# A change to a kernel

A Trainium2 kernel in Tile for eight cores. Each change is traced through the code before it is run; then its result is given, and at the end why.

## The inputs

From the reference program:

~~~python
kernel_name = 'mk_xattn_ffn_d1_seqx_r4_a4951e'
~~~

The reference program's inputs, by name, type and shape, before any split over the cores:

~~~text
x: bfloat16 [32, 112, 512]
ctx_512: bfloat16 [32, 375, 128]
L0_xattn_Wq: bfloat16 [512, 512]
L0_xattn_Wkv_expand: bfloat16 [1024, 128]
L0_xattn_Wout: bfloat16 [512, 512]
L0_ffn_gate_w: bfloat16 [8, 512]
L0_ffn_expert_fc1: bfloat16 [8, 352, 512]
L0_ffn_expert_fc2: bfloat16 [8, 352, 512]
L0_ffn_expert_proj: bfloat16 [8, 512, 352]
L0_ffn_shared_fc1: bfloat16 [1408, 512]
L0_ffn_shared_fc2: bfloat16 [1408, 512]
L0_ffn_shared_proj: bfloat16 [512, 1408]
L0_ffn_shared_gate_w: bfloat16 [1, 512]
~~~

## The kernel

This version passes the check below.

~~~python
import contextlib
import math
import concourse.bass as bass
from concourse import mybir
from concourse.libnrt import PhysicalAddress, get_dma_mask_from_physical, logical_to_physical_core_id
BF = mybir.dt.bfloat16
F32 = mybir.dt.float32
U32 = mybir.dt.uint32
ACT = mybir.ActivationFunctionType
ALU = mybir.AluOpType
AX = mybir.AxisListType
CAP = 160
FULL = 448
REST = 96
NB = 4
S = 112
D8 = ("core_a", "core_b", "hbm")
def input_shard_spec():
    return {
        "x": (D8, None, None),
        "ctx_512": (D8, None, None),
        "L0_ffn_expert_fc1": (D8, None, None),
        "L0_ffn_expert_fc2": (D8, None, None),
        "L0_ffn_expert_proj": (None, D8, None),
        "L0_ffn_shared_fc1": (D8, None),
        "L0_ffn_shared_fc2": (D8, None),
        "L0_ffn_shared_proj": (D8, None),
    }
def kernel(tc, ins, outs):
    nc = tc.nc
    x, ctx = ins["x"], ins["ctx_512"]
    Wq, Wkv, Wout = ins["L0_xattn_Wq"], ins["L0_xattn_Wkv_expand"], ins["L0_xattn_Wout"]
    gw, sgw = ins["L0_ffn_gate_w"], ins["L0_ffn_shared_gate_w"]
    ef1, ef2, ep = ins["L0_ffn_expert_fc1"], ins["L0_ffn_expert_fc2"], ins["L0_ffn_expert_proj"]
    sf1, sf2, sp = ins["L0_ffn_shared_fc1"], ins["L0_ffn_shared_fc2"], ins["L0_ffn_shared_proj"]
    out = outs[0]
    xs_d = nc.dram_tensor("xs_d", [8 * FULL, 512], BF)
    o_d = nc.dram_tensor("o_d", [8 * FULL, 512], BF)
    cnt = [0]
    def evac(o, i):
        cnt[0] += 1
        if cnt[0] % 2:
            nc.scalar.copy(o, i)
        else:
            nc.vector.tensor_copy(o, i)
    with (
        tc.sbuf_pool(name="const", bufs=1) as cp,
        tc.sbuf_pool(name="wts", bufs=1) as wp,
        tc.psum_pool(name="ps", bufs=8) as pp,
        contextlib.ExitStack() as stack,
    ):
        def mmtile(shape, dt=F32):
            return pp.tile(shape, dt, name="mm", tag="mm", bufs=8)
        evA = wp.tile([128, 8, 2, 4, 176], BF, name="evA")
        evB = wp.tile([128, 8, 2, 4, 352], BF, name="evB")
        evC = wp.tile([128, 8, 4, 3, 2, 64], BF, name="evC")
        evD = wp.tile([128, 8, 11, 64], BF, name="evD")
        evL = wp.tile([128, 2, 4, 3, 128], BF, name="evL")
        ident = cp.tile([128, 128], BF, name="ident")
        ones = cp.tile([128, 128], BF, name="ones")
        triu = cp.tile([S, S], BF, name="triu")
        iota8 = cp.tile([S, 8], F32, name="iota8")
        iotaE = cp.tile([S, 8], F32, name="iotaE")
        xsb = cp.tile([S, NB, 512], BF, name="xsb")
        gwT = cp.tile([128, 4, 9], BF, name="gwT")
        oh = cp.tile([S, NB, 2, 8], F32, name="oh")
        msel = cp.tile([S, NB, 8], BF, name="msel")
        top = cp.tile([S, NB, 8], F32, name="top")
        tix = cp.tile([S, NB, 8], U32, name="tix")
        lg = cp.tile([S, NB, 9], F32, name="lg")
        rowE = cp.tile([1, 8], BF, name="rowE")
        jk = cp.tile([S, NB, 2, 8], F32, name="jk")
        exw = cp.tile([S, NB, 8], F32, name="exw")
        es = cp.tile([S, NB, 1], F32, name="es")
        wts = cp.tile([S, NB, 2], F32, name="wts")
        sig = cp.tile([S, NB, 1], F32, name="sig")
        slot = cp.tile([S, NB, 2], U32, name="slot")
        last = cp.tile([REST, 8], F32, name="last")
        most = cp.tile([1, 1], F32, name="most")
        mostu = cp.tile([1, 1], U32, name="mostu")
        mnD = cp.tile([128, 11, 64], BF, name="mnD")
        halfc = cp.tile([S, 2], F32, name="halfc")
        nc.vector.memset(halfc[:], -0.5)
        ecst = cp.tile([S, 1, 1], F32, name="ecst")
        nc.vector.memset(ecst[:], math.e)
        nc.scalar.preload_act_table_set("natural_log_exp_and_others")
        def rstd_of(stat_in, n, pool, tag, bufs=1):
            st = pool.tile([S, n, 6], F32, name="st" + tag, bufs=bufs)
            mv = pool.tile([S, n, 2], F32, name="mv" + tag, bufs=bufs)
            rs = pool.tile([S, n, 1], F32, name="rs" + tag, bufs=bufs)
            for i in range(n):
                nc.vector.bn_stats(st[:, i, :], stat_in[i])
                nc.vector.bn_aggr(mv[:, i, :], st[:, i, :])
            nc.gpsimd.tensor_scalar_add(rs[:], mv[:, :, 1:2], 1e-5)
            nc.gpsimd.tensor_tensor(rs[:, :, 0], rs[:, :, 0], halfc[:, 0:n], ALU.pow)
            return mv, rs
        if True:
            stack2 = stack.enter_context(contextlib.ExitStack())
            ap = stack2.enter_context(tc.sbuf_pool(name="attn", bufs=1))
            ctxT = ap.tile([128, FULL], BF, name="ctxT")
            wkT = ap.tile([128, 1024], BF, name="wkT")
            woT = ap.tile([128, 4, 512], BF, name="woT")
            qT = ap.tile([128, 4, FULL], BF, name="qT")
            kT = ap.tile([128, 4, FULL], BF, name="kT")
            vv = ap.tile([S, NB, 16, 32], BF, name="vv")
            E = ap.tile([128, 16, S], BF, name="E")
            mask4 = ap.tile([S, 1, S], BF, name="mask4")
            Mt = [ap.tile([S, 128], BF, name="Mt%d" % b) for b in range(NB)]
            mp = stack.enter_context(tc.sbuf_pool(name="mid", bufs=1, side="right", reuse_waits="tile"))
            wq2 = mp.tile([128, 2, 4, 512], BF, name="wq2", tag="tx")
            xnT = mp.tile([128, 4, FULL], BF, name="xnT", tag="txn")
            rawB = mp.tile([88, 2, 4, 512], BF, name="rawB", tag="ths", padded_shape=[128, 2, 4, 616])
            wor = mp.tile([128, 4, 512], BF, name="wor", tag="two")
            sp_ = stack2.enter_context(tc.sbuf_pool(name="start", bufs=1))
            stack.enter_context(tc.manual_schedule())
            def raw(shape, name):
                return sp_.tile(shape, BF, name=name)
            wqr, wqT = wq2[:, 0], wq2[:, 1]
            ctxr = raw([S, NB, 128], "ctxr")
            wkr = raw([128, 8, 128], "wkr")
            xns = [sp_.tile([S, 512], BF, name="xn", tag="xn", bufs=4) for b in range(NB)]
            rawA = raw([88, 2, 2, 512], "rawA")
            mnA = raw([128, 2, 4, 176], "mnA")
            gr = sp_.tile([S, 512], BF, name="gr", tag="xn", bufs=4)
            rawC = raw([128, 4, 352], "rawC")
            rawD = raw([128, 4, 128], "rawD")
            rawE = raw([64, 8, 48], "rawE")
            rawF = raw([64, 3, 8, 16], "rawF")
            mnB = raw([128, 2, 4, 352], "mnB")
            mnC = raw([128, 4, 3, 2, 64], "mnC")
            xv = x[:, :, :].rearrange("b p c -> p b c")
            wqv = Wq[:, :].rearrange("(k p) c -> p k c", p=128)
            nc.sync.dma_start(out=xsb[:, 0:2], in_=xv[:, 0:2])
            nc.scalar.dma_start(out=wkr[:], in_=Wkv[:, :].rearrange("(k p) c -> p k c", p=128))
            nc.sync.dma_start(out=ctxr[:], in_=ctx[:, 0:S, :].rearrange("b p c -> p b c"))
            nc.scalar.dma_start(out=wqr[:, :, 0:256], in_=wqv[:, :, 0:256])
            nc.sync.dma_start(out=xsb[:, 2:4], in_=xv[:, 2:4])
            nc.scalar.dma_start(out=wqr[:, :, 256:512], in_=wqv[:, :, 256:512])
            nc.sync.dma_start(out=rawA[:, 0], in_=sf1[:, :].rearrange("(k p) c -> p k c", p=88))
            nc.sync.dma_start(out=rawA[:, 1], in_=sf2[:, :].rearrange("(k p) c -> p k c", p=88))
            for f, wsrc in enumerate((ef1, ef2)):
                nc.sync.dma_start(out=rawB[:, f], in_=wsrc[0, :, :].rearrange("(k p) c -> p k c", p=88))
            nc.sync.dma_start(out=wor[:], in_=Wout[:, :].rearrange("(k p) c -> p k c", p=128))
            for e2 in range(2):
                nc.sync.dma_start(out=rawC[64 * e2:64 * e2 + 64],
                                  in_=ep[:, :, :].rearrange("(a t) c f -> t c a f", t=2)[e2])
            spv = sp[:, :].rearrange("c (r f) -> c r f", r=8)
            nc.sync.dma_start(out=rawD[0:64], in_=spv[:, 0:4, 0:128])
            nc.sync.dma_start(out=rawD[64:128], in_=spv[:, 4:8, 0:128])
            nc.sync.dma_start(out=rawE[:], in_=spv[:, :, 128:176])
            nc.sync.dma_start(out=gr[0:8, :], in_=gw[:, :])
            nc.sync.dma_start(out=gr[8:9, :], in_=sgw[:, :])
            nc.vector.memset(ones[:], 1.0)
            nc.gpsimd.affine_select(out=ident[:], in_=ones[:], pattern=[[-1, 128]], compare_op=ALU.is_equal,
                                    fill=0.0, base=0, channel_multiplier=1)
            wt = mmtile([128, 512])
            for _ in range(32):
                nc.tensor.matmul(wt[:, 0:128], ones[:], ones[:], start=True, stop=True)
            nc.vector.memset(mnD[:], 0.0)
            nc.vector.memset(mask4[:], 0.0)
            nc.vector.memset(E[:], 0.0)
            nc.gpsimd.affine_select(out=mask4[:], in_=mask4[:], pattern=[[0, 1], [-1, S]], compare_op=ALU.is_ge,
                                    fill=-1e30, base=0, channel_multiplier=1)
            cc_block = contextlib.ExitStack()
            cc = cc_block.enter_context(tc.collective(replica_groups=[list(range(8))],
                                                      shared_outs=[evA[:], evB[:], evC[:], evD[:]], sems=4))
            def send(i, ev, o, m):
                cc.remote_dma_broadcast_einops(o, m, remote_sem=cc.sems[i], repeat="R p f -> S p R f")
                cc.wait_inc(cc.sems[i], 16, acquire=[ev[:]])
            def xn_n(p, mv, rs):
                for i in range(2):
                    b = 2 * p + i
                    nc.vector.tensor_scalar(xns[b][:], xsb[:, b, :], mv[:, i, 0:1], rs[:, i, :], ALU.subtract, ALU.mult)
            ln1 = rstd_of([xsb[:, 0, :], xsb[:, 1, :]], 2, sp_, "1_0")
            xn_n(0, *ln1)
            ln1 = rstd_of([xsb[:, 2, :], xsb[:, 3, :]], 2, sp_, "1_1")
            for b in range(NB):
                nc.gpsimd.tensor_copy(Mt[b][:, 0:S], mask4[:, 0, :])
            nc.gpsimd.affine_select(out=E[:], in_=E[:], pattern=[[0, 16], [-1, S]], compare_op=ALU.not_equal,
                                    fill=1.0, base=0, channel_multiplier=1)
            nc.gpsimd.affine_select(out=E[:], in_=E[:], pattern=[[-1, 16], [0, S]], compare_op=ALU.not_equal,
                                    fill=1.0, base=-S, channel_multiplier=1)
            def tr_half(src, dst, h, copy):
                t = mmtile([128, 1024], BF)
                for c2 in range(2):
                    cc_ = h * 2 + c2
                    for k in range(4):
                        o = c2 * 512 + k * 128
                        nc.tensor.transpose(t[:, o:o + 128], src[:, k, cc_ * 128:cc_ * 128 + 128], ident[:])
                copy(dst[:, 2 * h:2 * h + 2, :].rearrange("p a b -> p (a b)"), t[:])
            t = mmtile([128, 1024], BF)
            for k in range(8):
                nc.tensor.transpose(t[:, k * 128:k * 128 + 128], wkr[:, k, :], ident[:])
            nc.scalar.copy(wkT[:], t[:])
            t = mmtile([128, 1024], BF)
            for b in range(NB):
                nc.tensor.transpose(t[:, b * S:b * S + S], ctxr[:, b, :], ident[0:S, 0:S])
            nc.scalar.copy(ctxT[:], t[:, 0:448])
            tr_half(wqr, wqT, 0, nc.scalar.copy)
            tr_half(wqr, wqT, 1, nc.scalar.copy)
            for g in range(4):
                t = mmtile([128, 512])
                nc.tensor.matmul(t[:, 0:448], wkT[:, g * 128:g * 128 + 128], ctxT[:], start=True, stop=True)
                nc.vector.tensor_copy(kT[:, g, :], t[:, 0:448])
                if g == 1:
                    xn_n(1, *ln1)
            def xn_t(b):
                t = mmtile([128, 1024], BF)
                for c in range(4):
                    nc.tensor.transpose(t[:, c * S:c * S + S], xns[b][:, c * 128:c * 128 + 128], ident[0:S, 0:S])
                nc.scalar.copy(xnT[:, :, b * S:(b + 1) * S], t[:, 0:448].rearrange("p (a q) -> p a q", a=4))
            xn_t(0)
            xn_t(1)
            tA = []
            for f in range(2):
                t = mmtile([128, 1024], BF)
                for c in range(4):
                    for k in range(2):
                        o = c * 176 + k * 88
                        nc.tensor.transpose(t[:, o:o + 88], rawA[:, f, k, c * 128:c * 128 + 128], ident[0:88, 0:88])
                tA.append(t)
            def q_half(h):
                th = slice(224 * h, 224 * h + 224)
                for g2 in range(2):
                    t = mmtile([128, 512])
                    for g in range(2):
                        for c in range(4):
                            nc.tensor.matmul(t[:, 224 * g:224 * g + 224], wqT[:, c, (2 * g2 + g) * 128:(2 * g2 + g) * 128 + 128], xnT[:, c, th],
                                             start=c == 0, stop=c == 3, skip_group_check=True)
                    nc.scalar.mul(qT[:, 2 * g2:2 * g2 + 2, th], t[:, 0:448].rearrange("p (g q) -> p g q", g=2), 1.0 / (32.0 ** 0.5))
            q_half(0)
            nc.scalar.copy(mnA[:, 0].rearrange("p a b -> p (a b)"), tA[0][:, 0:704])
            nc.vector.tensor_copy(mnA[:, 1].rearrange("p a b -> p (a b)"), tA[1][:, 0:704])
            send(0, evA, evA[:].rearrange("p r a b c -> p r (a b c)"), mnA[:].rearrange("p a b c -> p (a b c)"))
            xn_t(2)
            xn_t(3)
            def fill_v(b):
                t = mmtile([S, 512])
                nc.tensor.matmul(t[:], ctxT[:, b * S:b * S + S], wkT[:, 512:1024], start=True, stop=True)
                nc.scalar.copy(vv[:, b].rearrange("p h d -> p (h d)"), t[:])
            nc.gpsimd.affine_select(out=triu[:], in_=ones[0:S, 0:S], pattern=[[1, S]], compare_op=ALU.is_gt,
                                    fill=0.0, base=0, channel_multiplier=-1)
            nc.gpsimd.iota(iota8[:], [[1, 8]], base=0, channel_multiplier=0, allow_small_or_imprecise_dtypes=True)
            nc.gpsimd.iota(iotaE[:], [[FULL, 8]], base=0, channel_multiplier=0, allow_small_or_imprecise_dtypes=True)
            nc.gpsimd.tensor_copy(rowE[:], iotaE[0:1, :])
            nc.gpsimd.tensor_copy(rawF[:].rearrange("p l r i -> p r l i"), rawE[:].rearrange("p r (l i) -> p r l i", l=3))
            for k in range(2):
                nc.sync.dma_start(
                    out=xs_d[:, :].rearrange("(e r) c -> e r c", e=8)[:, 80 * k:80 * k + 80, :].rearrange("e p c -> p e c"),
                    in_=mnD[0:80].rearrange("p a b -> p (a b)")[:, 0:512].rearrange("p (o c) -> p o c", o=1).to_broadcast([80, 8, 512]))
            def fill_b(f, h):
                def go():
                    t = mmtile([128, 1024], BF)
                    for c2 in range(2):
                        c = h * 2 + c2
                        for k in range(4):
                            o = c2 * 352 + k * 88
                            nc.tensor.transpose(t[:, o:o + 88], rawB[:, f, k, c * 128:c * 128 + 128], ident[0:88, 0:88])
                    nc.scalar.copy(mnB[:, f, 2 * h:2 * h + 2, :].rearrange("p a b -> p (a b)"), t[:, 0:704])
                    if f == 1 and h == 1:
                        send(1, evB, evB[:].rearrange("p r a b c -> p r (a b c)"), mnB[:].rearrange("p a b c -> p (a b c)"))
                return go
            def fill_c(h):
                def go():
                    t = mmtile([128, 1024], BF)
                    for a2_ in range(2):
                        a = h * 2 + a2_
                        for ch in range(3):
                            o = a2_ * 384 + ch * 128
                            b0 = (0, 128, 224)[ch]
                            nc.tensor.transpose(t[:, o:o + 128], rawC[:, a, b0:b0 + 128], ident[:])
                    (nc.scalar.copy if h else nc.vector.tensor_copy)(mnC[:, 2 * h:2 * h + 2].rearrange("p a b c d -> p (a b c d)"), t[:, 0:768])
                    if h == 1:
                        nc.scalar.mul(mnC[0:32, 2 * h:2 * h + 2, 2, :, :], mnC[0:32, 2 * h:2 * h + 2, 2, :, :], 0.0)
                    else:
                        nc.vector.memset(mnC[0:32, 2 * h:2 * h + 2, 2, :, :], 0.0)
                    if h == 1:
                        send(2, evC, evC[:].rearrange("p r a b c d -> p r (a b c d)"), mnC[:].rearrange("p a b c d -> p (a b c d)"))
                return go
            def fill_d():
                t = mmtile([128, 1024], BF)
                for j in range(4):
                    nc.tensor.transpose(t[:, j * 128:j * 128 + 128], rawD[:, j, :], ident[:])
                for l in range(3):
                    nc.tensor.transpose(t[:, 512 + l * 64:576 + l * 64], rawF[:, l].rearrange("p r i -> p (r i)"), ident[0:64, 0:64])
                tv = t[:, 0:512].rearrange("p (j h c) -> p j h c", j=4, h=2)
                nc.scalar.copy(mnD[:, 0:4, :], tv[:, :, 0, :])
                nc.scalar.copy(mnD[:, 4:8, :], tv[:, :, 1, :])
                nc.scalar.copy(mnD[:, 8:11, :], t[:, 512:704].rearrange("p (l c) -> p l c", l=3))
            def fill_g():
                t = mmtile([128, 1024], BF)
                for c in range(4):
                    nc.tensor.transpose(t[:, c * 16:c * 16 + 9], gr[0:9, c * 128:c * 128 + 128], ident[0:9, 0:9])
                nc.scalar.copy(gwT[:], t[:, 0:64].rearrange("p (c n) -> p c n", c=4)[:, :, 0:9])
            fills = [fill_b(0, 0), fill_b(0, 1), fill_b(1, 0), fill_b(1, 1),
                     lambda: tr_half(wor, woT, 0, nc.scalar.copy), lambda: tr_half(wor, woT, 1, nc.vector.tensor_copy),
                     fill_c(0), fill_c(1), fill_g, fill_d]
            def fill():
                if fills:
                    fills.pop(0)()
            a2 = stack2.enter_context(tc.sbuf_pool(name="att2", bufs=2))
            MTs, PTs, AOs, AOTs, nrm = {}, {}, {}, {}, {}
            def toks(b):
                return slice(b * S, (b + 1) * S)
            def st_a(b):
                for t2 in range(2):
                    sps = [mmtile([S, 512]) for jj in range(2)]
                    for jj in range(2):
                        nc.tensor.matmul(sps[jj][:, 0:448], ident[0:S, 0:S], mask4[:].to_broadcast([S, 4, S]),
                                         start=True, stop=False, skip_group_check=True)
                    for g in range(4):
                        for jj in range(2):
                            r = slice(32 * (2 * t2 + jj), 32 * (2 * t2 + jj) + 32)
                            nc.tensor.matmul(sps[jj][:, g * S:g * S + S], qT[r, g, toks(b)], kT[r, g, toks(b)],
                                             start=False, stop=g == 3, skip_group_check=True)
                    for jj in range(2):
                        c0 = S + 8 * t2 + 4 * jj
                        nc.vector.tensor_reduce(
                            out=Mt[b][:, c0:c0 + 4],
                            in_=sps[jj][:, 0:448].rearrange("p (g k) -> p g k", g=4),
                            axis=AX.X, op=ALU.max, negate=True)
            def st_bt(b):
                t = mmtile([128, 1024], BF)
                nc.tensor.transpose(t[:, 0:S], Mt[b][:], ident[0:S, 0:S])
                MTs[b] = a2.tile([128, S], BF, name="MT", bufs=3)
                nc.scalar.copy(MTs[b][:], t[:, 0:S])
            def st_be(b):
                PT = PTs[b] = a2.tile([S, 16, S], BF, name="PT", bufs=2)
                for t2 in range(2):
                    sps = [mmtile([S, 512]) for jj in range(2)]
                    for jj in range(2):
                        for g in range(4):
                            h = (2 * t2 + jj) * 4 + g
                            nc.tensor.matmul(sps[jj][:, g * S:g * S + S], E[:, h, :], MTs[b][:],
                                             start=g == 0, stop=False, skip_group_check=True)
                    for g in range(4):
                        for jj in range(2):
                            r = slice(32 * (2 * t2 + jj), 32 * (2 * t2 + jj) + 32)
                            nc.tensor.matmul(sps[jj][:, g * S:g * S + S], kT[r, g, toks(b)], qT[r, g, toks(b)],
                                             start=False, stop=g == 3, skip_group_check=True)
                    for jj in range(2):
                        j = 2 * t2 + jj
                        nc.scalar.activation(PT[:, 4 * j:4 * j + 4, :].rearrange("p g q -> p (g q)"),
                                             sps[jj][:, 0:448], ACT.Exp)
            def st_c(b):
                o_, d_ = mmtile([128, 4, S]), mmtile([128, 4, S])
                for w, dst in ((None, d_), (vv, o_)):
                    for g in range(4):
                        for j in range(4):
                            nc.tensor.matmul(dst[32 * j:32 * j + 32, g, :],
                                             ones[0:S, 0:32] if w is None else w[:, b, 4 * g + j, :],
                                             PTs[b][:, 4 * j + g, :], start=True, stop=True, skip_group_check=True)
                rc = a2.tile([128, 4, S], F32, name="rc", bufs=2)
                nc.scalar.activation(rc[:], d_[:], ACT.Ln)
                nc.scalar.activation(rc[:], rc[:], ACT.Exp, scale=-1.0)
                AOTs[b] = (o_, rc)
            def st_cm(b):
                o_, rc = AOTs[b]
                AOTs[b] = a2.tile([128, 4, S], BF, name="AOT", bufs=3)
                nc.vector.tensor_tensor(AOTs[b][:], o_[:], rc[:], ALU.mult)
            def st_dw(b):
                t = mmtile([S, 512])
                for g in range(4):
                    nc.tensor.matmul(t[:], AOTs[b][:, g, :], woT[:, g, :], start=g == 0, stop=g == 3)
                nrm[b] = t
            def st_dx(b):
                nc.vector.tensor_tensor(x2[:, b, :], nrm[b][:], xsb[:, b, :], ALU.add)
                mv, rs = rstd_of([x2[:, b, :]], 1, a2, "2_%d" % b, 1)
                nrm[b] = (mv, rs)
            def st_dn(b):
                mv, rs = nrm[b]
                nc.vector.tensor_scalar(xn2s[b], x2[:, b, :], mv[:, 0, 0:1], rs[:, 0, :], ALU.subtract, ALU.mult)
            def st_et(b):
                t = mmtile([128, 1024], BF)
                for c in range(4):
                    nc.tensor.transpose(t[:, c * S:c * S + S], xn2s[b][:, c * 128:c * 128 + 128], ident[0:S, 0:S])
                nc.scalar.copy(xn2T[:, :, toks(b)], t[:, 0:448].rearrange("p (a q) -> p a q", a=4))
            def st_er(b):
                t = mmtile([S, 512])
                for c in range(4):
                    nc.tensor.matmul(t[:, 0:9], xn2T[:, c, toks(b)], gwT[:, c, :], start=c == 0, stop=c == 3)
                nc.vector.max(top[:, b, :], t[:, 0:8])
                nc.vector.max_index(tix[:, b, :], top[:, b, :], t[:, 0:8])
                nc.scalar.copy(lg[:, b, :], t[:, 0:9])
                nc.vector.tensor_tensor(oh[:, b], tix[:, b, 0:2].rearrange("p (k o) -> p k o", o=1).to_broadcast([S, 2, 8]),
                                        iota8[:].rearrange("p (o e) -> p o e", o=1).to_broadcast([S, 2, 8]), ALU.is_equal)
                nc.vector.tensor_tensor(msel[:, b, :], oh[:, b, 0, :], oh[:, b, 1, :], ALU.add)
            scat = []
            ranks = {}
            def route_p(b):
                t = ranks[b] = mmtile([S, 512])
                nc.tensor.matmul(t[:, 0:8], ones[0:1, 0:S], rowE[:], start=True, stop=False)
                for bb in range(b + 1):
                    nc.tensor.matmul(t[:, 0:8], triu[:] if bb == b else ones[0:S, 0:S], msel[:, bb, :], start=False, stop=bb == b)
            def route_v(b):
                nc.vector.tensor_tensor(jk[:, b], oh[:, b], ranks[b][:, 0:8].rearrange("p (o e) -> p o e", o=1).to_broadcast([S, 2, 8]), ALU.mult)
                with nc.allow_low_precision(reason="a whole number below 4096 and seven zeros"):
                    nc.vector.tensor_reduce(out=slot[:, b, :], in_=jk[:, b], axis=AX.X, op=ALU.add)
            def route_s(b):
                for k in range(2):
                    ins_ = nc.gpsimd.indirect_dma_start(out=xs_d[:, :], out_offset=bass.IndirectOffsetOnAxis(ap=slot[:, b, k:k + 1], axis=0),
                                                        in_=xn2s[b], in_offset=None)
                    ins_ = getattr(ins_, "ins", ins_)
                    for o_ in scat:
                        tc.declare_no_dep(ins_, o_, reason="the scatters write distinct rows")
                    scat.append(ins_)
            def count():
                t = mmtile([128, 512])
                for b in range(NB):
                    nc.tensor.matmul(t[:, 0:8], ones[0:S, :], msel[:, b, :], start=b == 0, stop=b == NB - 1)
                nc.vector.tensor_reduce(out=most[:], in_=t[0:1, 0:8], axis=AX.X, op=ALU.max)
                nc.vector.tensor_copy(mostu[:], most[:])
                nc.vector.tensor_scalar(last[:], t[0:REST, 0:8], 1.0, 0.0, ALU.subtract, ALU.max)
            def left_fc():
                for f in range(2):
                    for c in range(4):
                        nc.gpsimd.tensor_copy(evL[:, f, c].rearrange("p l (r i) -> p r l i", r=8),
                                              evA[:, :, f, c, 128:176].rearrange("p r (l i) -> p r l i", l=3))
            def shared_fc(pool, j, th):
                n = th.stop - th.start
                ts = [mmtile([128, 512]) for f in range(2)]
                for f in range(2):
                    for c in range(4):
                        nc.tensor.matmul(ts[f][:, 0:n], evA[:, j, f, c, 0:128] if j < 8 else evL[:, f, c, j - 8, :], xn2T[:, c, th],
                                         start=c == 0, stop=c == 3)
                sl = pool.tile([128, 224], BF, name="sl", bufs=2)
                nc.scalar.activation(sl[:, 0:n], ts[0][:, 0:n], ACT.Silu)
                nc.vector.tensor_tensor(hs[:, j, th], ts[1][:, 0:n], sl[:, 0:n], ALU.mult)
            H0, H1, Q2, Q3 = slice(0, 224), slice(224, 448), slice(224, 336), slice(336, 448)
            def S0(n=1):
                for _ in range(n):
                    shared_fc(a2, *sh.pop(0))
            sh = [(j, H0) for j in range(11)] + [(0, H1), (1, H1)] + [(j, Q2) for j in range(2, 11)] + [(j, Q3) for j in range(2, 11)]
            st_a(0); fill(); st_a(1); q_half(1); fill_v(0); fill(); st_bt(0); fill(); fill_v(1); st_a(2); st_be(0); st_bt(1); fill_v(2); fill(); left_fc(); st_a(3); st_be(1)
            st_c(0); st_bt(2); fill(); fill_v(3); st_cm(0); st_be(2); fill(); st_c(1); st_bt(3); st_cm(1)
            x2 = mp.tile([S, NB, 512], F32, name="x2", tag="tx")
            xn2T = mp.tile([128, 4, FULL], BF, name="xn2T", tag="txn")
            hs = mp.tile([128, 11, FULL], BF, name="hs", tag="ths")
            xn2a = mp.tile([128, 4, 512], BF, name="xn2a", tag="two")
            xn2s = [xn2a[0:S, b, :] for b in range(NB)]
            st_dw(0); st_dx(0); fill(); st_be(3); fill(); st_dw(1); fill(); st_dn(0); st_dx(1); st_et(0); st_c(2); st_cm(2); st_c(3); st_er(0); st_cm(3); st_dn(1); fill()
            st_dw(2); route_p(0); st_et(1); st_dw(3); route_v(0); st_dx(2); st_er(1); route_s(0); st_dn(2); st_dx(3)
            while fills:
                fill()
            S0(); route_p(1); route_v(1); st_et(2); S0(); st_er(2); route_s(1); st_dn(3); S0(); route_p(2); st_et(3); route_v(2); route_s(2); S0(); st_er(3); S0(2); route_p(3); route_v(3); route_s(3); count()
            nc.vector.tensor_tensor(exw[:], top[:], top[:, :, 0:1].to_broadcast([S, NB, 8]), ALU.subtract)
            S0(9)
            stack2.close()
            fp = stack.enter_context(tc.sbuf_pool(name="ffn", bufs=2, reuse_waits="tile"))
            xs_v = xs_d[:, :].rearrange("(e r) c -> e r c", e=8)
            o_v = o_d[:, :].rearrange("(e r) c -> e r c", e=8)
            xg = [fp.tile([128, 4, 512], BF, name="xg%d" % i, bufs=1) for i in range(2)]
            xl = [fp.tile([128, 512], BF, name="xl%d" % i, bufs=1) for i in range(2)]
            for i in range(2):
                nc.sync.dma_start(out=xg[i][:], in_=xs_v[4 * i:4 * i + 4, 0:128, :].rearrange("e p c -> p e c"))
                for e in range(4):
                    nc.sync.dma_start(out=xl[i][32 * e:32 * e + 32, :], in_=xs_v[4 * i + e, 128:CAP, :])
            most_r = nc.values_load(mostu[0:1, 0:1], min_val=0, max_val=FULL,
                                    skip_runtime_bounds_check_because="a count of at most 448 tokens")
            with tc.If(most_r > CAP):
                with tc.sbuf_pool(name="rest", bufs=2) as rp:
                    row = rp.tile([REST, 3], F32, name="row", bufs=1)
                    idf = rp.tile([REST, 8, 3], F32, name="idf", bufs=1)
                    idu = rp.tile([REST, 8, 3], U32, name="idu", bufs=1)
                    nc.gpsimd.iota(row[:], [[REST, 3]], base=CAP, channel_multiplier=1, allow_small_or_imprecise_dtypes=True)
                    nc.vector.tensor_tensor(idf[:], last[:].rearrange("p (e o) -> p e o", o=1).to_broadcast([REST, 8, 3]),
                                            row[:].rearrange("p (o r) -> p o r", o=1).to_broadcast([REST, 8, 3]), ALU.min)
                    nc.vector.tensor_tensor(idf[:], idf[:], iotaE[0:REST].rearrange("p (e o) -> p e o", o=1).to_broadcast([REST, 8, 3]), ALU.add)
                    nc.vector.tensor_copy(idu[:], idf[:])
                    with tc.For_i(0, 4) as a:
                        with tc.For_i(0, 2) as e2:
                            e = a * 2 + e2
                            idx = rp.tile([REST, 3], U32, name="idx")
                            nc.vector.tensor_copy(idx[:], idu[:, bass.ds(e, 1), :].rearrange("p e r -> p (e r)"))
                            xT = rp.tile([128, 4, 3 * REST], BF, name="xT")
                            for r in range(3):
                                xr = rp.tile([REST, 512], BF, name="xr")
                                nc.gpsimd.indirect_dma_start(out=xr[:], out_offset=None, in_=xs_d[:, :],
                                                             in_offset=bass.IndirectOffsetOnAxis(ap=idx[:, r:r + 1], axis=0))
                                t = mmtile([128, 1024], BF)
                                for c in range(4):
                                    nc.tensor.transpose(t[:, c * REST:c * REST + REST], xr[:, c * 128:c * 128 + 128], ident[0:REST, 0:REST])
                                nc.vector.tensor_copy(xT[:, :, r * REST:r * REST + REST],
                                                      t[:, 0:4 * REST].rearrange("p (a b) -> p a b", a=4))
                            hr = rp.tile([128, 3, 3 * REST], BF, name="hr")
                            for ch in range(3):
                                b0 = (0, 128, 224)[ch]
                                ts = [mmtile([128, 512]) for f in range(2)]
                                for f in range(2):
                                    for c in range(4):
                                        nc.tensor.matmul(ts[f][:, 0:3 * REST],
                                                         evB[:, bass.ds(e, 1), f, c, b0:b0 + 128].rearrange("p e f -> p (e f)"),
                                                         xT[:, c, :], start=c == 0, stop=c == 3)
                                sr = rp.tile([128, 3 * REST], BF, name="sr")
                                nc.scalar.activation(sr[:], ts[0][:, 0:3 * REST], ACT.Silu)
                                nc.vector.tensor_tensor(hr[:, ch, :], ts[1][:, 0:3 * REST], sr[:], ALU.mult)
                            for r in range(3):
                                t = mmtile([128, 512])
                                for ch in range(3):
                                    nc.tensor.matmul(t[0:REST, :], hr[:, ch, r * REST:r * REST + REST],
                                                     evC[:, :, bass.ds(a, 1), ch, bass.ds(e2, 1), :].rearrange("p r a t c -> p (r a t) c"),
                                                     start=ch == 0, stop=ch == 2)
                                orr = rp.tile([REST, 512], BF, name="orr")
                                nc.scalar.copy(orr[:], t[0:REST, :])
                                nc.sync.dma_start(out=o_d[bass.ds(e * FULL + (CAP + REST * r), REST), :], in_=orr[:])
            xlTs, xes, hes = {}, {}, {}
            def ex_l(i):
                xlTs[i] = fp.tile([128, 4, 128], BF, name="xlT")
                t = mmtile([128, 1024], BF)
                for c in range(4):
                    nc.tensor.transpose(t[:, c * 128:c * 128 + 128], xl[i][:, c * 128:c * 128 + 128], ident[:])
                nc.vector.tensor_copy(xlTs[i][:].rearrange("p a b -> p (a b)"), t[:, 0:512])
            def ex_x(e):
                t = mmtile([128, 1024], BF)
                for c in range(4):
                    nc.tensor.transpose(t[:, c * 128:c * 128 + 128], xg[e // 4][:, e % 4, c * 128:c * 128 + 128], ident[:])
                xe = xes[e] = fp.tile([128, 4, CAP], BF, name="xe", bufs=3)
                nc.vector.tensor_copy(xe[:, :, 0:128], t[:, 0:512].rearrange("p (a b) -> p a b", a=4))
                nc.gpsimd.tensor_copy(xe[:, :, 128:CAP], xlTs[e // 4][:, :, 32 * (e % 4):32 * (e % 4) + 32])
            def ex_f(e):
                ts = [mmtile([128, 512]) for f in range(2)]
                for f in range(2):
                    for ch in range(3):
                        b0 = (0, 128, 224)[ch]
                        for c in range(4):
                            nc.tensor.matmul(ts[f][:, ch * CAP:ch * CAP + CAP], evB[:, e, f, c, b0:b0 + 128], xes[e][:, c, :],
                                             start=c == 0, stop=c == 3, skip_group_check=True)
                sl = fp.tile([128, 3 * CAP], BF, name="sle")
                he = hes[e] = fp.tile([128, 3, CAP], BF, name="he", bufs=8)
                nc.scalar.activation(sl[:], ts[0][:, 0:3 * CAP], ACT.Silu)
                nc.vector.tensor_tensor(he[:].rearrange("p a b -> p (a b)"), ts[1][:, 0:3 * CAP], sl[:], ALU.mult)
            def ex_g(e):
                t = mmtile([128, 512])
                for ch in range(3):
                    nc.tensor.matmul(t[:], hes[e][:, ch, 0:128], evC[:, :, e // 2, ch, e % 2, :], start=ch == 0, stop=ch == 2)
                og = fp.tile([128, 512], BF, name="og", bufs=6)
                nc.scalar.copy(og[:], t[:])
                nc.sync.dma_start(out=o_d[e * FULL:e * FULL + 128, :], in_=og[:])
            def ex_gl(i):
                t = mmtile([128, 512])
                for ch in range(3):
                    for e4 in range(4):
                        e = 4 * i + e4
                        nc.tensor.matmul(t[32 * e4:32 * e4 + 32, :], hes[e][:, ch, 128:CAP], evC[:, :, e // 2, ch, e % 2, :],
                                         start=ch == 0, stop=ch == 2, skip_group_check=True)
                og = fp.tile([128, 512], BF, name="ogl")
                nc.vector.tensor_copy(og[:], t[:])
                for e4 in range(4):
                    nc.sync.dma_start(out=o_v[4 * i + e4, 128:CAP, :], in_=og[32 * e4:32 * e4 + 32, :])
            ex_l(0); ex_x(0); ex_x(1); ex_f(0); ex_x(2)
            send(3, evD, evD[:].rearrange("p r a b -> p r (a b)"), mnD[:].rearrange("p a b -> p (a b)"))
            cc_block.close()
            ex_f(1); ex_g(0); ex_x(3); ex_f(2); ex_g(1)
            ex_l(1); ex_x(4); ex_f(3); ex_g(2); ex_x(5); ex_f(4); ex_g(3); ex_gl(0)
            ex_x(6); ex_f(5); ex_g(4); ex_x(7); ex_f(6); ex_g(5); ex_f(7); ex_g(6); ex_gl(1); ex_g(7)
            nc.gpsimd.tensor_tensor(exw[:], ecst[:].to_broadcast([S, NB, 8]), exw[:], ALU.pow)
            nc.scalar.activation(sig[:], lg[:, :, 8:9], ACT.Tanh, scale=0.5)
            nc.vector.tensor_scalar(sig[:], sig[:], 0.5, 0.5, ALU.mult, ALU.add)
            nc.vector.tensor_reduce(out=es[:], in_=exw[:], axis=AX.X, op=ALU.add)
            nc.vector.reciprocal(es[:], es[:])
            nc.vector.tensor_tensor(wts[:], exw[:, :, 0:2], es[:].to_broadcast([S, NB, 2]), ALU.mult)
            evBf = evB[:].rearrange("p r a b c -> p (r a b c)")
            evO = [evBf[0:S, b * 4096:(b + 1) * 4096].rearrange("p (r c) -> p r c", r=8) for b in range(NB)]
            yo = fp.tile([S, NB, 512], BF, name="yo", bufs=1)
            ov = out[:, :, :].rearrange("(r b) p c -> b p r c", b=NB)
            pieces = [(0, 0, 512), (1, 0, 512), (2, 0, 512), (3, 0, 256), (3, 256, 256)]
            with tc.collective(replica_groups=[list(range(8))], shared_outs=[evB[:]], sems=len(pieces)) as cc:
                gts = [[fp.tile([S, 512], BF, name="gt%d" % k, bufs=4) for k in range(2)] for b in range(NB)]
                def gather(b):
                    for k in range(2):
                        nc.gpsimd.indirect_dma_start(out=gts[b][k][:], out_offset=None, in_=o_d[:, :],
                                                     in_offset=bass.IndirectOffsetOnAxis(ap=slot[:, b, k:k + 1], axis=0))
                def proj(b, c0=0, n=512):
                    t = mmtile([S, 512])
                    for j in range(11):
                        nc.tensor.matmul(t[:, 0:n], hs[:, j, toks(b)], evD[:, c0 // 64:(c0 + n) // 64, j, :], start=j == 0, stop=j == 10)
                    return t
                def add_k(b, k):
                    nc.vector.scalar_tensor_tensor(x2[:, b, :], gts[b][k][:], wts[:, b, k:k + 1], x2[:, b, :], ALU.mult, ALU.add)
                def final(b, t, c0=0, n=512):
                    nc.vector.scalar_tensor_tensor(yo[:, b, c0:c0 + n], t[:, 0:n], sig[:, b, :], x2[:, b, c0:c0 + n], ALU.mult, ALU.add)
                def S1(n):
                    for _ in range(n):
                        if sh:
                            shared_fc(fp, *sh.pop(0))
                def to_rank0(lo, hi):
                    for arm in tc.SwitchCoreId([mybir.EngineType.Pool, mybir.EngineType.SP], n=128):
                        rank = arm.logical % 8
                        phys = [logical_to_physical_core_id(arm.logical - rank + r, 0) for r in range(8)]
                        masks = [get_dma_mask_from_physical(phys[r], phys[0]) for r in range(8)]
                        if rank == 0:
                            if lo == 0:
                                cc.wait_entry_barrier(synchronizes=[evB[:]])
                            for i in range(lo, hi):
                                b, c0, n = pieces[i]
                                cs = slice(c0, c0 + n)
                                nc.sync.dma_start(out=ov[b][:, 0, cs], in_=yo[:, b, cs])
                                cc.wait_inc(cc.sems[i], sum(m.bit_count() for m in masks[1:]), acquire=[evO[b][:, :, cs]])
                                nc.sync.dma_start(out=ov[b][:, 1:8, cs], in_=evO[b][:, 1:8, cs])
                        else:
                            pa = PhysicalAddress.from_phys(phys[0], node_id=arm.node_id_4)
                            for i in range(lo, hi):
                                b, c0, n = pieces[i]
                                cs = slice(c0, c0 + n)
                                cc.remote_dma(evO[b][:, rank, cs], yo[:, b, cs], remote_sem=cc.sems[i], pid=pa.pnc,
                                              routing_id=pa.rid, dma_engine_mask=masks[rank])
                while sh and sh[0][1] != Q3:
                    S1(1)
                for b in range(3):
                    gather(b)
                ts_ = [proj(b) for b in range(3)]
                for b in range(2):
                    add_k(b, 0)
                    add_k(b, 1)
                    final(b, ts_[b])
                to_rank0(0, 2)
                gather(3)
                S1(1)
                add_k(2, 0)
                add_k(2, 1)
                final(2, ts_[2])
                S1(5)
                add_k(3, 0)
                S1(2)
                add_k(3, 1)
                S1(2)
                for b, c0, n in pieces[3:]:
                    final(b, proj(b, c0, n), c0, n)
                to_rank0(2, 5)
~~~

## The check

Each version is built for the chip and then run in the instruction-level simulator with its race detector on. The run must end, and the outputs must be finite and agree with the reference within bounds. A version can fail by a data race, a semaphore race, a deadlock, NaN or inf, wrong values, a read of memory that it has not written, or a refusal by the build. The simulator fills memory that was never written with NaN and refuses most reads of bytes that still belong to an earlier tile. Tile gives a tile its slot at its first write; tiles of one tag take their slots in the order in which the code first writes them, while other ready work may be reordered; a deadlock over slots is found when the kernel is built.

## Change 1, to the kernel above

~~~diff
--- before.py
+++ after.py
@@ -416,7 +416,7 @@
                     for c in range(4):
                         nc.gpsimd.tensor_copy(evL[:, f, c].rearrange("p l (r i) -> p r l i", r=8),
                                               evA[:, :, f, c, 128:176].rearrange("p r (l i) -> p r l i", l=3))
-            def shared_fc(pool, j, th):
+            def shared_fc(pool, j, th, later=False):
                 n = th.stop - th.start
                 ts = [mmtile([128, 512]) for f in range(2)]
                 for f in range(2):
@@ -425,12 +425,16 @@
                                          start=c == 0, stop=c == 3)
                 sl = pool.tile([128, 224], BF, name="sl", bufs=2)
                 nc.scalar.activation(sl[:, 0:n], ts[0][:, 0:n], ACT.Silu)
-                nc.vector.tensor_tensor(hs[:, j, th], ts[1][:, 0:n], sl[:, 0:n], ALU.mult)
-            H0, H1, Q2, Q3 = slice(0, 224), slice(224, 448), slice(224, 336), slice(336, 448)
+                def last():
+                    nc.vector.tensor_tensor(hs[:, j, th], ts[1][:, 0:n], sl[:, 0:n], ALU.mult)
+                if later:
+                    return last
+                last()
+            Q0, Q1, H0, H1, Q2, Q3 = slice(0, 112), slice(112, 224), slice(0, 224), slice(224, 448), slice(224, 336), slice(336, 448)
             def S0(n=1):
                 for _ in range(n):
                     shared_fc(a2, *sh.pop(0))
-            sh = [(j, H0) for j in range(11)] + [(0, H1), (1, H1)] + [(j, Q2) for j in range(2, 11)] + [(j, Q3) for j in range(2, 11)]
+            sh = [(0, Q0)] + [(j, H0) for j in range(1, 11)] + [(0, Q1)] + [(j, H1) for j in range(4)] + [(j, th) for th in (Q2, Q3) for j in range(4, 11)]
             st_a(0); fill(); st_a(1); q_half(1); fill_v(0); fill(); st_bt(0); fill(); fill_v(1); st_a(2); st_be(0); st_bt(1); fill_v(2); fill(); left_fc(); st_a(3); st_be(1)
             st_c(0); st_bt(2); fill(); fill_v(3); st_cm(0); st_be(2); fill(); st_c(1); st_bt(3); st_cm(1)
             x2 = mp.tile([S, NB, 512], F32, name="x2", tag="tx")
@@ -438,13 +442,13 @@
             hs = mp.tile([128, 11, FULL], BF, name="hs", tag="ths")
             xn2a = mp.tile([128, 4, 512], BF, name="xn2a", tag="two")
             xn2s = [xn2a[0:S, b, :] for b in range(NB)]
-            st_dw(0); st_dx(0); fill(); st_be(3); fill(); st_dw(1); fill(); st_dn(0); st_dx(1); st_et(0); st_c(2); st_cm(2); st_c(3); st_er(0); st_cm(3); st_dn(1); fill()
-            st_dw(2); route_p(0); st_et(1); st_dw(3); route_v(0); st_dx(2); st_er(1); route_s(0); st_dn(2); st_dx(3)
+            st_dw(0); st_dx(0); fill(); st_be(3); fill(); st_dw(1); fill(); st_dn(0); st_dx(1); st_et(0); st_c(2); st_cm(2); st_c(3); st_er(0); s_first = shared_fc(a2, *sh.pop(0), later=True); st_cm(3); st_dn(1)
+            st_dw(2); route_p(0); st_et(1); st_dw(3); route_v(0); st_dx(2); s_first(); st_er(1); route_s(0); st_dn(2); st_dx(3)
             while fills:
                 fill()
-            S0(); route_p(1); route_v(1); st_et(2); S0(); st_er(2); route_s(1); st_dn(3); S0(); route_p(2); st_et(3); route_v(2); route_s(2); S0(); st_er(3); S0(2); route_p(3); route_v(3); route_s(3); count()
+            S0(); route_p(1); route_v(1); S0(); st_et(2); S0(); st_er(2); route_s(1); st_dn(3); S0(2); route_p(2); st_et(3); route_v(2); route_s(2); S0(); st_er(3); S0(2); route_p(3); route_v(3); route_s(3); count()
             nc.vector.tensor_tensor(exw[:], top[:], top[:, :, 0:1].to_broadcast([S, NB, 8]), ALU.subtract)
-            S0(9)
+            S0(8)
             stack2.close()
             fp = stack.enter_context(tc.sbuf_pool(name="ffn", bufs=2, reuse_waits="tile"))
             xs_v = xs_d[:, :].rearrange("(e r) c -> e r c", e=8)
@@ -615,15 +619,15 @@
                     final(b, ts_[b])
                 to_rank0(0, 2)
                 gather(3)
-                S1(1)
                 add_k(2, 0)
                 add_k(2, 1)
                 final(2, ts_[2])
-                S1(5)
-                add_k(3, 0)
-                S1(2)
-                add_k(3, 1)
-                S1(2)
+                S1(4)
+                for k in range(2):
+                    part = fp.tile([S, 512], F32, name="part")
+                    nc.scalar.mul(part[:], gts[3][k][:], wts[:, 3, k:k + 1])
+                    nc.gpsimd.tensor_tensor(x2[:, 3, :], x2[:, 3, :], part[:], ALU.add)
+                S1(11)
                 for b, c0, n in pieces[3:]:
                     final(b, proj(b, c0, n), c0, n)
                 to_rank0(2, 5)
~~~

### Trace

**1. The diff, hunk by hunk.**
- `shared_fc` gains `later=False`. Its last multiply moves into an inner `last()`, returned or called. Touches: two `mm` PSUM tiles, one `sl`, `hs`.
- New slices `Q0`, `Q1`; the list `sh` is rebuilt.
- One `fill()` leaves the `st_dw(0)` line. `s_first = shared_fc(a2, *sh.pop(0), later=True)` enters after `st_er(0)`, and `s_first()` enters after `st_dx(2)`.
- The `S0` calls are moved: 1+1+1+2+1+2 = 8, then `S0(8)`.
- In the tail, `add_k(3, 0)` and `add_k(3, 1)` become a ScalarE multiply into the new tile `part` (F32, [112, 512], pool `fp`, `bufs=2`) and a GpSimd add into `x2[:, 3, :]`. The `S1` calls become 4 and 11.

**2. Does `sh` still cover `hs`?** j=0 has `Q0` 0–112, `Q1` 112–224 and `H1` 224–448. j=1..3 have `H0` and `H1`. j=4..10 have `H0`, `Q2` and `Q3`. Every j covers 0–448 exactly once. The length is 1+10+1+4+7+7 = 30.

**3. Which entry is popped where?** `s_first` takes (0,Q0). The eight early `S0` pops take (1,H0) to (8,H0). `S0(8)` takes (9,H0), (10,H0), (0,Q1), (0..3,H1) and (4,Q2), which makes 17. Thirteen remain: six `Q2` and seven `Q3`. `while sh and sh[0][1] != Q3` takes the six. `S1(4)` takes four, and `S1(11)` takes three, its `if sh:` stopping the rest. No pop hits an empty list.

**4. Is any column of `xn2T` read before it is written?** (0,Q0) reads columns 0–112, written by `st_et(0)`, earlier on the same line. The first `S0` reads (1,H0), columns 0–224; `st_et(1)` is on an earlier line. The first entry above column 224 is (0,H1), inside `S0(8)`, after `st_et(3)`. This closes. On the reading side, `proj(0..2)` needs `hs` columns 0–336 for all j, and the while loop has drained every `Q2`. `proj(3)` comes after `S1(11)`, so `Q3` is complete.

**5. Names.** Does `def last()` spoil the const tile `last` that `count()` and the `If` use? The inner function is local to `shared_fc`; `count` sees the outer variable. `hs` is assigned before the first call. `j`, `th`, `ts` and `sl` are parameters or locals of one call, so the delayed closure keeps its own values.

**6. The moved fill.** Ten fills: four before `st_a(3)` (the `fill_b` ones), two on the second line (`woT`), then on the third line `fill_c(0)`, `fill_c(1)` and `fill_g`. `fill_g` writes `gwT` before `st_er(0)` reads it. The tenth, `fill_d`, now runs in `while fills:`. It writes `mnD`, whose reader is `send(3, ...)`, far below. The zero DMA that reads `mnD` is traced before either place, so the write still follows that read as a tracked dependency. `woT` is complete before `st_dw(0)`.

**7. PSUM slots while `s_first` is open.** Numbering `mm` tiles from `st_c(2)`: 1,2 (`o_`,`d_`); 3,4 for `st_c(3)`; 5 `st_er(0)`; 6,7 `s_first`; 8 `st_dw(2)`; 9 `route_p(0)`; 10 `st_et(1)`; 11 `st_dw(3)`; 12 `st_er(1)`; 13 `fill_d`; 14,15 the first `S0`. With eight slots in rotation:
- 9 needs 1, released by `st_cm(2)`, earlier.
- 10 needs 2, released by the `Ln`.
- 11 needs 3, released by `st_cm(3)`, which stands before `st_dw(2)`.
- 12 needs 4 (`Ln`); 13 needs 5, read by the router operations of `st_er(0)`.
- 15 needs 7, released by `s_first()`, traced before `st_er(1)`.

Vector work ahead of `s_first()` is `st_cm(3)`, `st_dn(1)`, `route_v(0)` and `st_dx(2)`. These wait on tiles 3, 9 and 8, and none needs a slot that only `s_first()` frees. No cycle. A freer choice of slot only relaxes this.

**8. `sl`, `hs` and `evA`.** `sl` has two slots: `s_first` takes one, the first `S0` the other, and the second `S0` waits for the reader `s_first()`, already traced. Only `sl[:, 0:112]` is written and read. `hs` takes tag `ths` from `rawB`, whose last reader is `fill_b(1, 1)`, the fourth fill. PE reads `evA[:, 0, f, c, 0:128]` earlier than before. Its writer is announced by `cc.wait_inc(cc.sems[i], 16, acquire=[ev[:]])` in `send(0, ...)`, and `left_fc` reads `evA` even earlier. j=0 does not touch `evL`.

**9. New ScalarE multiply.** `nc.scalar.mul(part[:], gts[3][k][:], wts[:, 3, k:k + 1])` has a bf16 SBUF input, an F32 SBUF output and a [112, 1] F32 factor. The Trainium skill's ScalarE page allows a per-partition pointer as the scale of an ACTIVATE, evaluated in fp32. The other printed `scalar.mul` calls use constants, so only the builder's acceptance of an access pattern there is not shown. `wts` is filled by the `exw`/`es` multiply before the collective, and `gts[3]` by `gather(3)`, traced above it.

**10. New GpSimd add.** `nc.gpsimd.tensor_tensor(x2[:, 3, :], x2[:, 3, :], part[:], ALU.add)` uses only SBUF F32 operands, so the ban on PSUM for GpSimd is not touched. The k=1 add reads what k=0 wrote on the same partitions, so each core reads its own partitions; the dependency is tracked too. The value is x2 + w0·g0 + w1·g1, as in `add_k`, with fp32 intermediates. `final(3, ...)` reads `x2[:, 3]` afterwards.

**11. Can the new queue order hang?** Pool order is `to_rank0(0, 2)`, `gather(3)`, two adds, `to_rank0(2, 5)`. On rank 0 the first waits for peers' pieces 0 and 1, which peers send without needing `part`. ACT order is four Silus, two multiplies, three Silus. The multiplies wait for `gather(3)` and for `part` slots, which two buffers provide. PE may stall on `mm` slots behind those Silus, but `gather(3)` needs no PE work behind them. Pieces 3 and 4 follow the adds on every core. No cycle.

**12. Space, in bytes per partition.** `wts` pool: 22528+45056+24576+11264+6144 = 109568. `const`: 7840 with 32-byte padding. `mid`: 8192+3584+9856+4096 = 25728. These give 143136. `fp`: 8192+2048+2048+3840+1920+7680+6144+2048+4096+8192+896 = 47104, plus `part` 2×2048 = 51200. `rest`: 13600. Total 207936, even if `rest` and all of `fp` are counted together. The Trainium skill's SBUF page gives about 208 KiB usable. The attention phase, unchanged, comes to about 210000, above this sum, so the growth sets no new peak.

**13. Weighing.** Nothing found fails. The riskiest new access is the pair of held `mm` tiles over `st_dw(2)` to `st_dw(3)`, closed by `s_first()` standing before `st_er(1)` and the next `S0`. What remains open is the pointer factor in `scalar.mul` and scheduling effects not printed. The forecast is a pass.

Verdict before the run: it passes the check (chance of passing: 89 in 100).

### Result

The version passed the check.

## Why change 1 passed

A near version read memory that it had not written, or went out of bounds:

~~~text
concourse.bass_interp.WorkerFailure: Worker process crashed during simulation: 1 (exit code 1), 2 (exit code 1), 3 (exit code 1), 4 (exit code 1), 5 (exit code 1), 6 (exit code 1), 7 (exit code 1), 8 (exit code 1)
Worker 1 raised RuntimeError: Attempt to read data for sbuf tensor xn2T_828 (id: 85) accessed memory that's potentially conflicting with
- xnT_155 (line 111, id: 49)
(The other workers' errors are in this exception's `raised`, and on stderr.)
~~~

From that version to this one:

~~~diff
--- before.py
+++ after.py
@@ -431,9 +431,9 @@
                     return last
                 last()
-            H0, H1, Q2, Q3 = slice(0, 224), slice(224, 448), slice(224, 336), slice(336, 448)
+            Q0, Q1, H0, H1, Q2, Q3 = slice(0, 112), slice(112, 224), slice(0, 224), slice(224, 448), slice(224, 336), slice(336, 448)
             def S0(n=1):
                 for _ in range(n):
                     shared_fc(a2, *sh.pop(0))
-            sh = [(j, H0) for j in range(11)] + [(j, H1) for j in range(4)] + [(j, th) for th in (Q2, Q3) for j in range(4, 11)]
+            sh = [(0, Q0)] + [(j, H0) for j in range(1, 11)] + [(0, Q1)] + [(j, H1) for j in range(4)] + [(j, th) for th in (Q2, Q3) for j in range(4, 11)]
             st_a(0); fill(); st_a(1); q_half(1); fill_v(0); fill(); st_bt(0); fill(); fill_v(1); st_a(2); st_be(0); st_bt(1); fill_v(2); fill(); left_fc(); st_a(3); st_be(1)
             st_c(0); st_bt(2); fill(); fill_v(3); st_cm(0); st_be(2); fill(); st_c(1); st_bt(3); st_cm(1)
~~~

The easiest break was the early shared product, issued after `st_er(0)` while only block 0 of `xn2T` exists. `xn2T` takes tag `txn` from `xnT`, and its columns 112 to 224 are first written by `st_et(1)`, one line after `s_first`.

The line that keeps it right is `sh = [(0, Q0)] + [(j, H0) for j in range(1, 11)] + [(0, Q1)] + ...`. The first pop takes `Q0`, columns 0 to 112, which `st_et(0)` has written under the new name. `(0, Q1)` is popped only inside `S0(8)`, after `st_et(1)`.

In the near version the list began `[(j, H0) for j in range(11)]`, so with the early call placed as here the first pop reads `xn2T[:, c, 0:224]`. Half of that range still belongs to `xnT`. The message names that pair: a read of `xn2T` in bytes potentially conflicting with `xnT`. Tracing order gives a read no later writer to wait for. The rule that decides is the checker's: it refuses most reads of bytes that still belong to an earlier tile, this matmul's among them.

On a chip. No chip run of this version is shown, and a pass in the simulator leaves that open.

The trace in hindsight. The forecast was right, and step 4 decided it: `s_first` reads columns 0 to 112, written by `st_et(0)`, and the first `S0` follows `st_et(1)`. The last step ranks the two held `mm` tiles as riskiest; the near run shows that the narrow read of `xn2T` was the place. The result settles step 9's doubt about a pointer factor in `scalar.mul` and the scheduling doubt in step 13.

Step 12's count of about 210000 for the attention phase has no sum behind it. Recounts of `sh` (30, 17 popped, 13 left), the 109568 and the `fp` growth of 4096 hold. Two steps have a false detail that does not change the verdict. Step 7 numbers the tiles of `st_c` as `o_`, `d_`, but the loop `((None, d_), (vv, o_))` writes `d_` first and a slot is taken at the first write; so, under step 7's assumption of slots in rotation, tiles 9 and 11 would take the slots freed by the `Ln`, tiles 10 and 12 those freed by `st_cm(2)` and `st_cm(3)`, and `st_cm(3)` reads tile 4, not 3. All of these releases still stand earlier in the code. Step 11 puts the wait for the peers' pieces in the Pool order, but `cc.wait_inc` as called here holds no engine: the wait falls on the later `nc.sync` DMA that reads `evO`.

To carry over. When work is pulled forward over a tile that takes its slot from an older one, compare the exact columns it reads with the blocks already written under the new name at that point in the code.
